# A change to a kernel

A Trainium2 kernel in raw Bass. Each change is traced through the code before it is run; then its result is given, and at the end why.

## The inputs

The reference program's inputs, by name, type and shape:

~~~text
L0_attn_x: float32 [1, 2048, 128]
L0_attn_Wq: float32 [128, 128]
L0_attn_bq: float32 [128]
L0_attn_Wk: float32 [128, 128]
L0_attn_bk: float32 [128]
L0_attn_Wv: float32 [128, 128]
L0_attn_bv: float32 [128]
L0_attn_Wo: float32 [128, 128]
L0_attn_bo: float32 [128]
L0_attn_U: float32 [8, 8]
L0_attn_V: float32 [8, 8]
L0_ffn_Wqkv: float32 [6, 128, 3072]
L0_ffn_q_scale: float32 [6, 64]
L0_ffn_k_scale: float32 [6, 64]
L0_ffn_Wo: float32 [6, 1024, 128]
L0_ffn_ln_g: float32 [6, 128]
L0_ffn_ln_b: float32 [6, 128]
L0_ffn_W1: float32 [6, 128, 682]
L0_ffn_b1: float32 [6, 682]
L0_ffn_W2: float32 [6, 341, 128]
L0_ffn_b2: float32 [6, 128]
~~~

## The kernel

This version passes the check below. Parts that the changes do not touch are left out, as marked.

~~~python
from contextlib import ExitStack
import numpy as np
import concourse.bass as bass
from concourse import mybir
F32 = mybir.dt.float32
BF16 = mybir.dt.bfloat16
F32R = mybir.dt.float32r
ALU = mybir.AluOpType
ACT = mybir.ActivationFunctionType
AX = mybir.AxisListType
P = 128
T = 2048
NT = T // P
CH = 512
NC = T // CH
# ... lines 16 to 19 left out
MAXROW = len(PAIRS) * HD
STACK = 64
VC = 32
DEPTH = 6
DH = 64
INNER = H * DH
WIN = 32
NP = H // 2
FF = int(P * 4 * 2 / 3)
FM = -(-FF // P)
FL = FF - (FM - 1) * P
NEG = -1.0e30
def tables():
# ... lines 33 to 36 left out
    base = (half.astype(np.float64) + 0.4 * DH) / (1.4 * DH)
    base = np.concatenate([base, base])
    local = (np.arange(T) % P - P // 2) / (WIN // 2)
    scale = base[None, :] ** local[:, None]
# ... lines 41 to 43 left out
    rot = np.stack([8.0 * lay(cos * scale), 8.0 * lay(sin * scale), lay(cos / scale), lay(sin / scale)], 1)
    carry = np.tile(base ** (P / (WIN // 2)), 2)[:, None]
# ... lines 46 to 49 left out
    ident = np.eye(P)
    f = lambda a: np.ascontiguousarray(a, dtype=np.float32)
    return {"rot": f(rot), "carry": f(carry), "mask": f(mask), "ident": f(ident)}
# ... lines 53 to 58 stand in the diff
EVERY = 5
CUTS = [(n, layer, slice(c, c + width)) for n, width, total in (("Wqkv", CH, 3 * INNER), ("W1", FF, 2 * FF))
        for layer in range(DEPTH) for c in range(0, total, width)]
V_BANKS = (5, 6, 7, 4)
SCALE = 1.0 / float(np.sqrt(np.float32(HD)))
SEMS = ("ld_id ld_tab ld_x0 ld_x1 ld_w ld_bd const zeroA idb lnA sqA rA_arg rA_ln rA_exp rA_fix fold_mm fold xT_mm xT skew z_mm z_hi z_rest z_mid z_sub z_low "
        "v_mm va ld_stack0 ld_stack1 ld_stack2 ld_stack3 sc_mm sc_max nm_max nm_T nm_part ld_max0 ld_max1 pr_mm E_out0 E_out1 E_out2 pv o_ev "
        "ld_o0 ld_o1 ld_cut cut st_cut "
        "ld_wqkv0 ld_wqkv1 ld_wqkv2 ld_wo ld_mask mask zeroB ld_gains0 ld_gains1 ld_w1 ld_w2 ld_cols0 ld_cols1 ld_rot0 ld_rot1 "
        "q_out k_out v_out qT_out0 qT_out1 kT_out0 kT_out1 oT_out y_out mean_out var_out up_out0 up_out1 up_out2 down_out att_out fin_out "
        "x_hi x_lo proj0 proj1 proj2 sq0 sq1 ss0 ss1 rB_arg rB_ln rB_exp rB_sq rB_t rB_f rB_r "
# ... lines 70 to 76 stand in the diff
    def wait_ge(self, sem, count):
        if count > self.top.get(sem.name, 0):
            self.e.wait_ge(sem, count)
# ... lines 80 to 100 stand in the diff
       "finish": "fin_out"}
def bank_users():
    users, last = {}, {}
    def take(stage, unit):
        if unit is not None:
            of = BANKS[stage][unit % 2]
            users[stage, unit] = [last[b] for b in of if b in last]
# ... lines 108 to 114 stand in the diff
        take("output", tile(u - 5))
# ... lines 116 to 130 stand in the diff
    for u in range(H * NT + AHEAD):
        for c in range(NC):
            if u >= AHEAD:
# ... lines 134 to 139 left out
def memory(nc, ctx, d):
# ... lines 141 to 144 left out
    m.x_rows = d["x"].rearrange("a (i p) d -> p (a i) d", p=P)
    def sb(c, n, shape, dt=F32):
        return c.enter_context(nc.sbuf_tensor(n, shape, dt))
    def ps(c, n, shape, dt=F32):
        return c.enter_context(nc.psum_tensor(n, shape, dt))
    m.stream = [sb(ctx, f"stream{i}", [P, T + 1]) for i in range(2)]
# ... lines 151 to 153 left out
    m.ones = sb(ctx, "ones", [P, P])
    m.carry = sb(ctx, "carry", [P, 1])
    m.mask_bf = sb(ctx, "mask_bf", [P, 2, NP, 2 * WIN], BF16)
    with ExitStack() as a:
# ... lines 158 to 176 left out
        m.PT = [sb(a, f"PT{i}", [P, CH]) for i in range(NPT)]
        m.w_raw_b, m.w_cut_b = sb(a, "w_raw_b", [P, CH]), sb(a, "w_cut_b", [P, 2, CH], F32R)
        m.o_h = [sb(a, f"o_h{i}", [P, CH]) for i in range(2)]
        m.S_ps = [ps(a, f"S_ps{i}", [P, 2, CH]) for i in range(2)]
        m.E_ps = [ps(a, f"E_ps{i}", [P, CH]) for i in range(3)]
        m.O_ps = ps(a, "O_ps", [P, CH])
        m.banks = [m.S_ps[0][:, 0, :], m.S_ps[0][:, 1, :], m.S_ps[1][:, 0, :], m.S_ps[1][:, 1, :], m.E_ps[0][:, :],
                   m.E_ps[1][:, :], m.E_ps[2][:, :], m.O_ps[:, :]]
    with ExitStack() as b:
        m.w_1 = sb(b, "w_1", [P, 2, 2 * FF], F32R)
        m.rot = [sb(b, f"rot{i}", [P, 4, DH]) for i in range(2)]
        m.x_cut = [sb(b, f"x_cut{i}", [P, 2, P], F32R) for i in range(2)]
        m.w_2, m.b_1, m.cols = sb(b, "w_2", [P, FM, P]), [sb(b, f"b_1{i}", [P, 2, FM]) for i in range(2)], [
            sb(b, f"cols{i}", [P, 3]) for i in range(2)]
# ... lines 191 to 204 left out
        m.mxB = sb(b, "mxB", [P, 3, H])
        m.o_T = sb(b, "o_T", [P, NP, P])
        m.xl, m.xl_cut = sb(b, "xl", [P, CH]), sb(b, "xl_cut", [P, 2, CH], F32R)
# ... lines 208 to 216 stand in the diff
    return m
def stack_rows(h, size):
    return slice(64 * (h % 2), 64 * (h % 2) + size)
def rows_of(h):
    return slice(h * HD, (h + 1) * HD)
def place(u):
    layer, i = divmod(u, NT)
    return layer, i, slice(i * P, (i + 1) * P)
def chunk_cols(g, skew=0):
    return slice(g * CH + skew, (g + 1) * CH + skew)
def mlp_width(k):
    return P if k < FM - 1 else FL
# ... lines 229 to 241 left out
class Banks:
    def __init__(self, m, s):
        self.m, self.s = m, s
    def one(self, stage, unit):
        b, = BANKS[stage][unit % 2]
        return self.m.ps[b // 2][:, b % 2, :]
    def two(self, stage, unit):
        return self.m.ps[BANKS[stage][unit % 2][0] // 2][:, :, :]
    def wait_free(self, w, stage, unit):
        for had, n in self.m.users[stage, unit]:
            w.wait_ge(self.s[OUT[had]], n + 1 - (CHUNKS - NC if had == "finish" else 0))
def wait_part_a(w, s):
    w.wait_ge(s["skew"], 2 * NC)
# ... lines 255 to 265 left out
def sync_a(e, w, m, s, d):
    for i in range(2):
        half = slice(i * NT // 2, (i + 1) * NT // 2)
        e.dma_start(m.x_tok[:, half, :], m.x_rows[:, half, :]).then_inc(s[f"ld_x{i}"], 16)
# ... lines 270 to 279 left out
    def stack(h):
        sl, base = h // 2 % 2, 64 * (h % 2)
        w.wait_ge(s["pr_mm"], 64 * (h - 3))
        w.wait_ge(s["zeroA"], 11)
        for part, done in enumerate(("z_hi", "z_mid", "z_low")):
# ... lines 285 to 290 left out
    def cut_weights(k):
        if 0 < k <= len(CUTS):
            n, layer, c = CUTS[k - 1]
# ... lines 294 to 296 left out
        if k < len(CUTS):
            n, layer, c = CUTS[k]
# ... lines 299 to 331 left out
def sync_b(e, w, m, s, d, out_rows):
# ... lines 333 to 345 left out
    def load_w1(n):
        for k in range(FM):
            w.wait_ge(s[f"up_mm{k}"], NC * n)
        for k in range(2):
            e.dma_start(m.w_1[:, k, :].bitcast(F32), m.cut_dram["W1"][k, n]).then_inc(s["ld_w1"], 16)
    def load_w2(n):
        w.wait_ge(s["down_mm"], NC * n)
        e.dma_start(m.w_2[:, 0:FM - 1, :], d["W2"][n][0:(FM - 1) * P, :].rearrange("(k p) n -> p k n", p=P)).then_inc(s["ld_w2"], 16)
        e.dma_start(m.w_2[0:FL, FM - 1, :], d["W2"][n][(FM - 1) * P:FF, :]).then_inc(s["ld_w2"], 16)
    def load_cols(n):
        b, cols, b_1, sem = d["b1"][n], m.cols[n % 2], m.b_1[n % 2], s[f"ld_cols{n % 2}"]
        w.wait_ge(s["down_out"], NC * (n - 1))
        for i in range(2):
            for k in range(FM):
                o, r = i * FF + k * P, mlp_width(k)
                e.dma_start(b_1[0:r, i, k:k + 1], b[o:o + r].rearrange("(p o) -> p o", o=1)).then_inc(sem, 16)
        for i, nme in enumerate(("ln_g", "ln_b", "b2")):
            e.dma_start(cols[:, i:i + 1], d[nme][n].rearrange("(p o) -> p o", o=1)).then_inc(sem, 16)
# ... lines 364 to 384 left out
    def load_sums():
        e.dma_start(m.sums[:, :], m.l_dram.rearrange("h (k c) -> (h k) c", k=P // H)).then_inc(s["ld_sums"], 16)
    def store_sums():
        w.wait_ge(s["sums_rec"], 1)
        e.dma_start(m.r_dram.rearrange("h (k c) -> (h k) c", k=P // H), m.sums[:, :]).then_inc(s["st_sums"], 16)
    def load_dense(g):
        w.wait_ge(s["st_sums"], 16)
        w.wait_ge(s["att_norm"], g)
        w.wait_ge(s["att_mm"], g)
        e.dma_start(m.y_part[:, :], m.y_dram[:, chunk_cols(g)]).then_inc(s["ld_att"], 16)
# ... lines 395 to 406 stand in the diff
    load_gains(0)
    load_sums()
# ... lines 409 to 415 stand in the diff
        if 0 < n < DEPTH and i == 0:
            load_qkv(n, 0)
        if tile(x - 3) is not None:
            shift_v(x - 3)
        if x == 8:
            store_sums()
# ... lines 422 to 428 stand in the diff
            load_wo(n)
# ... lines 430 to 436 stand in the diff
        if 0 < n < DEPTH and i == 0:
            load_qkv(n, 1)
        n, i = divmod(x - 7, NT)
        if 0 < n < DEPTH and i == 0:
            load_w1(n)
        n, i = divmod(x - 0, NT)
# ... lines 443 to 445 left out
            move_probs(x - 3)
        n, i = divmod(x, NT)
        if 0 <= n < DEPTH - 1 and i == NT // 2:
# ... lines 449 to 455 stand in the diff
        w.wait_ge(s["const"], 1 + i)
        e.memset(m.stream[i][64:P, 0:1], 0.0).then_inc(s["const"], 1)
    w.wait_ge(s["const"], 3)
    e.memset(m.bdV[:, :], 0.0).then_inc(s["zeroA"], 1)
    e.memset(m.bdU[:, :], 0.0).then_inc(s["zeroA"], 1)
    for h in range(4):
        rows = slice(64 * (h % 2) + 32, 64 * (h % 2) + STACK)
        w.wait_ge(s["zeroA"], 2 * h + 2)
        e.memset(m.QS[h // 2][rows, :], 0.0).then_inc(s["zeroA"], 1)
        w.wait_ge(s["zeroA"], 2 * h + 3)
        e.memset(m.KS[h // 2][rows, :], 1.0).then_inc(s["zeroA"], 1)
    w.wait_ge(s["zeroA"], 10)
    e.memset(m.va[:, :, :, :], 1.0).then_inc(s["zeroA"], 1)
    for g in range(NC):
        w.wait_ge(s["xT"], g + 1)
        w.wait_ge(s["zeroA"], 11)
        w.wait_ge(s["skew"], 2 * g)
        e.tensor_copy(m.stream[0][0:64, chunk_cols(g)], m.xn_T[0:64, chunk_cols(g)]).then_inc(s["skew"], 1)
        w.wait_ge(s["skew"], 2 * g + 1)
        e.tensor_copy(m.stream[0][64:P, chunk_cols(g, 1)], m.xn_T[64:P, chunk_cols(g)]).then_inc(s["skew"], 1)
    w.wait_ge(s["skew"], 2 * NC)
    for k, (n, layer, c) in enumerate(CUTS):
# ... lines 478 to 481 left out
        e.tensor_copy(hi, raw).then_inc(s["cut"], 1)
        w.wait_ge(s["cut"], 2 * k + 1)
        e.tensor_tensor(lo, raw, hi, ALU.subtract).then_inc(s["cut"], 1)
def gpsimd_b(e, w, m, s):
    view = lambda a: a.rearrange("p (h d) -> p h d", h=H)
    def low_x(u):
        if u is None:
            return
        layer, i, c = place(u)
        w.wait_ge(s["x_hi"], u + 1)
        e.tensor_tensor(m.x_cut[u % 2][:, 1, :], m.stream[0][:, c], m.x_cut[u % 2][:, 0, :], ALU.subtract).then_inc(s["x_lo"], 1)
    def scale_probs(u):
# ... lines 494 to 497 left out
        e.tensor_tensor(pb[:, :, :, :], pb[:, :, :, :],
                        m.mxB[:, 2, :].unsqueeze(1).unsqueeze(3).to_broadcast([P, 2, H, WIN]), ALU.mult).then_inc(s["pnorm"], 1)
    def rotary(u):
        if u is None:
            return
        layer, st = u // NT, u % 2
        w.wait_ge(s[f"ld_rot{st}"], 16 * (u // 2 + 1))
        w.wait_ge(s[f"ld_gains{layer % 2}"], 96 * (layer // 2 + 1))
# ... lines 506 to 509 left out
        e.tensor_tensor(m.rt[st][:, :, :], m.rot[st][:, :, :], m.gains[layer % 2][:, :, :], ALU.mult).then_inc(s["rt"], 1)
# ... lines 511 to 562 left out
def scalar_a(e, w, m, s, d):
# ... lines 564 to 579 left out
    def high_part(i, g):
        n = "qk"[i]
        w.wait_ge(s["z_mm"], NC * i + g + 1)
        e.activation(m.zp[n][:, 0, chunk_cols(g)], m.banks[(5 + NC * i + g) % 8], ACT.Identity,
                     bias=m.b_z["b" + n][:, 0:1]).then_inc(s["z_hi"], 1)
# ... lines 585 to 596 left out
        bank = m.banks[V_BANKS[g]]
# ... lines 598 to 620 left out
def scalar_b(e, w, m, s):
    banks = Banks(m, s)
# ... lines 623 to 629 left out
    def root_estimate(u):
# ... lines 631 to 638 left out
        e.activation(r[2][:, :], r[1][:, :], ACT.Exp, scale=-0.5).then_inc(s["rB_exp"], 1)
        w.wait_ge(s["rB_exp"], u + 1)
        e.activation(r[1][:, :], r[2][:, :], ACT.Square).then_inc(s["rB_sq"], 1)
    def turned_q(u, hf):
        if u is None:
            return
        bank = banks.one(f"q_turn{hf}", u).rearrange("p (a b) -> p a b", b=P)
        w.wait_ge(s[f"turn0{hf}"], u + 1)
        w.wait_ge(s["score_mm"], u)
        e.activation(m.q_T[:, 4 * hf:4 * hf + 4, :], bank, ACT.Copy).then_inc(s[f"qT_out{hf}"], 1)
    def turned_k(u, hf):
        if u is None:
            return
        bank = banks.one(f"k_turn{hf}", u).rearrange("p (a b) -> p a b", b=P)
        w.wait_ge(s[f"turn1{hf}"], u + 1)
        w.wait_ge(s["score_mm"], u - 1)
        w.wait_ge(s["zeroB"], 2)
        e.activation(m.k_T[u % 2][:, 4 * hf:4 * hf + 4, WIN:WIN + P], bank, ACT.Copy).then_inc(s["k_kept"], 1)
        w.wait_ge(s["score_mm"], u)
        w.wait_ge(s["ld_tab"], 16)
        e.activation(m.k_T[(u + 1) % 2][:, 4 * hf:4 * hf + 4, 0:WIN], bank[:, :, P - WIN:P], ACT.Copy,
                     scale=m.carry[:, 0:1]).then_inc(s[f"kT_out{hf}"], 1)
    def values_out(u):
# ... lines 662 to 665 left out
        e.activation(m.o_T[:, :, :].rearrange("p (g j) i -> p g (j i)", g=2), banks.two("values", u), ACT.Copy).then_inc(s["oT_out"], 1)
    def exponentials(u):
        if u is None:
            return
        pb, sc = m.pr[u % 2], banks.two("score", u).rearrange("p a (h w c) -> p (a h) w c", w=2, c=WIN)
        w.wait_ge(s["sm_max"], u + 1)
        w.wait_ge(s["pT"], u - 1)
        for h in range(H):
            a = e.activation(pb[:, :, h, :], sc[:, h, :, :], ACT.Exp, bias=m.mxB[:, 0, h:h + 1], scale=1.0)
        a.then_inc(s["smexp"], 1)
    def keep_v(u):
# ... lines 677 to 682 left out
        e.activation(m.v[u % NV][:, :].rearrange("p (a b) -> p a b", a=2), banks.two("v", u), ACT.Copy).then_inc(s["v_out"], 1)
    def high_x(u):
        if u is None:
            return
        layer, i, c = place(u)
        if layer:
            w.wait_ge(s["down_out"], (layer - 1) * NC + i // NC + 1)
        for j in range(3):
            w.wait_ge(s[f"proj{j}"], u - 1)
        e.activation(m.x_cut[u % 2][:, 0, :], m.stream[0][:, c], ACT.Copy).then_inc(s["x_hi"], 1)
# ... lines 693 to 736 stand in the diff
            w.wait_ge(s["up_out2"], c)
        if k == 1:
# ... lines 739 to 746 stand in the diff
        w.wait_ge(s["att_mm"], g + 1)
        e.activation(m.att[:, chunk_cols(g)], banks.one("att", g), ACT.Identity, bias=m.bo[:, 0:1]).then_inc(s["att_out"], 1)
    e.preload_act_table_set("natural_log_exp_and_others")
    wait_part_a(w, s)
    for u in range(FIRST, LAST):
        exponentials(tile(u - 4))
        squares(tile(u - 2), 1)
        turned_q(tile(u - 3), 0)
        turned_q(tile(u - 3), 1)
# ... lines 756 to 772 stand in the diff
def vector_a(e, w, m, s):
    mean, var = m.stat[:, 0, :], m.stat[:, 1, :]
    c, t, r = m.stat[:, 2, :], m.stat[:, 3, :], m.stat[:, 4, :]
    halves = [slice(i * NT // 2, (i + 1) * NT // 2) for i in range(2)]
    wide = lambda a: a.unsqueeze(2).to_broadcast([P, NT // 2, P])
    for i, hf in enumerate(halves):
        x = m.x_tok[:, hf, :]
        w.wait_ge(s[f"ld_x{i}"], 16)
        e.tensor_reduce(mean[:, hf], x, AX.X, ALU.add).then_inc(s["lnA"], 1)
        w.wait_ge(s["lnA"], 3 * i + 1)
        e.tensor_scalar(mean[:, hf], mean[:, hf], 1.0 / P, None, ALU.mult).then_inc(s["lnA"], 1)
        w.wait_ge(s["lnA"], 3 * i + 2)
        e.tensor_tensor(x, x, wide(mean[:, hf]), ALU.subtract).then_inc(s["lnA"], 1)
    for i, hf in enumerate(halves):
        w.wait_ge(s["sqA"], i + 1)
        e.tensor_reduce(var[:, hf], m.sq[:, hf, :], AX.X, ALU.add).then_inc(s["lnA"], 1)
    w.wait_ge(s["lnA"], 8)
    e.tensor_scalar(c, var, 1.0 / P, 1e-5, ALU.mult, ALU.add).then_inc(s["rA_arg"], 1)
    w.wait_ge(s["rA_exp"], 1)
    e.tensor_tensor(t, r, r, ALU.mult).then_inc(s["rA_fix"], 1)
    w.wait_ge(s["rA_fix"], 1)
    e.scalar_tensor_tensor(out=t, in0=t, scalar=-0.5, in1=c, op0=ALU.mult, op1=ALU.mult).then_inc(s["rA_fix"], 1)
    w.wait_ge(s["rA_fix"], 2)
    e.scalar_tensor_tensor(out=r, in0=t, scalar=1.5, in1=r, op0=ALU.add, op1=ALU.mult).then_inc(s["rA_fix"], 1)
    w.wait_ge(s["rA_fix"], 3)
    for i, hf in enumerate(halves):
        e.tensor_tensor(m.sq[:, hf, :], m.x_tok[:, hf, :], wide(r[:, hf]), ALU.mult).then_inc(s["lnA"], 1)
    for i, n in enumerate(("Wq", "Wk", "Wv")):
        w.wait_ge(s["fold_mm"], i + 1)
        e.tensor_scalar(m.w_z[n][:, :], m.banks[i + 1][:, 0:P], SCALE if i == 0 else 1.0, None, ALU.mult).then_inc(s["fold"], 1)
    for i, n in enumerate(("bq", "bk")):
        w.wait_ge(s["fold_mm"], i + 4)
        e.tensor_scalar(m.b_z[n][:, :], m.banks[i + 4][:, 0:1], SCALE if i == 0 else 1.0, None, ALU.mult).then_inc(s["fold"], 1)
# ... lines 806 to 812 left out
    e.tensor_tensor(m.bo[:, :], m.bo[:, :], m.banks[0][:, 0:1], ALU.add).then_inc(s["fold"], 1)
    def high_rest(i, g):
        n, c = "qk"[i], chunk_cols(g)
        w.wait_ge(s["z_hi"], NC * i + g + 1)
        e.scalar_tensor_tensor(out=m.z[n][:, c], in0=m.banks[(5 + NC * i + g) % 8], scalar=m.b_z["b" + n][:, 0:1],
                               in1=m.zp[n][:, 0, c], op0=ALU.add, op1=ALU.subtract).then_inc(s["z_rest"], 1)
    def low_part(i, g):
        n, c = "qk"[i], chunk_cols(g)
        w.wait_ge(s["z_mid"], NC * i + g + 1)
        e.tensor_tensor(m.z[n][:, c], m.z[n][:, c], m.zp[n][:, 1, c], ALU.subtract).then_inc(s["z_sub"], 1)
# ... lines 823 to 853 left out
def vector_b(e, w, m, s):
    banks = Banks(m, s)
# ... lines 856 to 870 left out
    def rotate_cos(u, i):
# ... lines 872 to 878 left out
        e.tensor_tensor(view(m.tcs[u % 2][i][:, :]), raw, wide(m.rt[u % 2][:, 2 * i, :], DH), ALU.mult).then_inc(s[f"rot{n}_c"], 1)
    def rotate_sin(u, i):
# ... lines 881 to 888 left out
        e.tensor_tensor(ts[:, :, 0:half], raw[:, :, half:DH], wide(sn[:, 0:half], half), ALU.mult).then_inc(s[f"rot{n}_s"], 1)
        e.tensor_tensor(ts[:, :, half:DH], raw[:, :, 0:half], wide(sn[:, half:DH], half), ALU.mult).then_inc(s[f"{n}_out"], 1)
    def wait_x(layer, g):
        if layer:
            w.wait_ge(s["down_out"], (layer - 1) * NC + g + 1)
# ... lines 894 to 900 left out
    def maxima(u):
# ... lines 902 to 905 left out
        e.tensor_reduce(m.mxB[:, 0, :], banks.two("score", u).rearrange("p a (b c) -> p (a b) c", c=2 * WIN), AX.X, ALU.max,
                        negate=True).then_inc(s["sm_max"], 1)
    def prob_sums(u):
# ... lines 909 to 911 left out
        e.tensor_reduce(m.mxB[:, 1, :], m.pr[u % 2][:, :, :, :].rearrange("p w h c -> p h w c"), AX.XY, ALU.add).then_inc(s["sm_sum"], 1)
# ... lines 913 to 918 left out
    def residual_1(u):
        if u is None:
            return
        layer, i, c = place(u)
        o, bank = slice(c.start + 1, c.stop + 1), banks.one("output", u)
        w.wait_ge(s["y_mm"], u + 1)
        wait_x(layer, i // NC)
        wait_x(layer, min(i // NC + 1, NC - 1))
        e.tensor_tensor(m.stream[1][0:64, c], bank[0:64, 0:P], m.stream[0][0:64, c], ALU.add)
        e.tensor_tensor(m.stream[1][64:P, o], bank[64:P, 0:P], m.stream[0][64:P, o], ALU.add).then_inc(s["y_out"], 1)
# ... lines 929 to 1008 stand in the diff
    def dense_norm(g):
        if g is None:
            return
        w.wait_ge(s["ld_att"], 16 * (H + 1) * (g + 1))
        e.tensor_tensor(m.y_part[:, :], m.y_part[:, :], m.r_part[:, :], ALU.mult).then_inc(s["att_norm"], 1)
    wait_part_a(w, s)
    w.wait_ge(s["ld_mask"], 16)
# ... lines 1016 to 1048 stand in the diff
    for i, n in enumerate(("Wq", "Wk", "Wv")):
        e.matmul(m.banks[1 + i][:, 0:P], m.w_raw[n][:, :], m.bdV[:, :], start=True, stop=True).then_inc(s["fold_mm"], 1)
    for i, n in enumerate(("bq", "bk", "bv")):
        e.matmul(m.banks[4 + i][:, 0:1], m.bdV[:, :], m.b_col[n][:, :], start=True, stop=True).then_inc(s["fold_mm"], 1)
# ... lines 1053 to 1063 left out
    for i, n in enumerate(("Wq", "Wk")):
        for g in range(NC):
# ... lines 1066 to 1068 left out
            e.matmul(m.banks[(5 + NC * i + g) % 8], m.w_z[n][:, :], m.xn_T[:, chunk_cols(g)], start=True, stop=True).then_inc(s["z_mm"], 1)
    for g in range(NC):
        bank = m.banks[V_BANKS[g]]
        w.wait_ge(s["z_rest"], 2 * NC if g == NC - 1 else g + 1)
        for j in range(4):
            i, c = 4 * g + j, slice(j * P, (j + 1) * P)
            mm = e.matmul(bank[:, c], m.xn_T[:, i * P:(i + 1) * P], m.w_z["Wv"][:, :], start=(j == 0), stop=True, skip_group_check=True)
        mm.then_inc(s["v_mm"], 1)
    w.wait_ge(s["z_rest"], NC)
    turns = ExpTurns(m, s)
    def scores(h, i, hf):
        n, sl, rows = (h * NT + i) * 2 + hf, h // 2 % 2, stack_rows(h, MAXROW)
        w.wait_ge(s[f"ld_stack{h % 4}"], 32 * len(PAIRS) * (h // 4 + 1))
        w.wait_ge(s["sc_max"], n - 1)
        for c in range(2):
            k = (2 * hf + c) * CH
            mm = e.matmul(m.S_ps[n % 2][:, c, :], m.QS[sl][rows, i * P:(i + 1) * P], m.KS[sl][rows, k:k + CH],
                          start=True, stop=True)
        mm.then_inc(s["sc_mm"], 1)
    def probs(h, j, c):
        n, sl, rows = (h * NT + j) * NC + c, h // 2 % 2, stack_rows(h, STACK)
# ... lines 1090 to 1121 left out
def tensor_b(e, w, m, s):
    banks = Banks(m, s)
    def cut_product(bank, left, right):
        e.matmul(bank, left[0], right[0], start=True, stop=False)
        e.matmul(bank, left[0], right[1], start=False, stop=False)
        return e.matmul(bank, left[1], right[0], start=False, stop=True)
    def project(u, which):
        if u is None:
            return
        bank, xc = banks.two("qkv"[which], u), m.x_cut[u % 2]
# ... lines 1132 to 1135 left out
        for hf in range(2):
            o = which * INNER + hf * CH
            mm = cut_product(bank[:, hf, :], [xc[:, k, :] for k in range(2)], [m.w_qkv[:, k, o:o + CH] for k in range(2)])
        mm.then_inc(s[f"proj{which}"], 1)
    def turn(u, i, hf):
# ... lines 1141 to 1143 left out
        bank = banks.one(name, u).rearrange("p (a b) -> p a b", b=P)
# ... lines 1145 to 1149 left out
        t.then_inc(s[f"turn{i}{hf}"], 1)
    def score(u):
        if u is None:
            return
        bank, kt = banks.two("score", u).rearrange("p a (b c) -> p a b c", c=2 * WIN), m.k_T[u % 2]
# ... lines 1155 to 1163 left out
        for p in range(NP):
            for par in range(2):
                r = slice(DH * par, DH * (par + 1))
                for q in range(P // WIN):
                    mm = e.matmul(bank[WIN * q:WIN * (q + 1), par, p, :], m.q_T[r, p, WIN * q:WIN * (q + 1)],
                                  kt[r, p, WIN * q:WIN * q + 2 * WIN], start=False, stop=True, skip_group_check=True)
        mm.then_inc(s["score_mm"], 1)
    def values(u):
        if u is None:
            return
        bank = banks.two("values", u).rearrange("p g (j a b i) -> p (g j) a b i", a=2, b=2, i=WIN)
# ... lines 1175 to 1178 left out
        for j in range(NP):
            for b, v in enumerate((m.vs[u % 2], m.v[u % NV])):
                for par in range(2):
                    at, d = slice(DH * par, DH * (par + 1)), (2 * j + par) * DH
                    mm = e.matmul(bank[at, j, :, b, :], v[:, d:d + DH], m.xy[u % 2][:, b, :, par * NP + j, :],
                                  start=(b == 0 and j % (NP // 2) == 0), stop=True, skip_group_check=True)
        mm.then_inc(s["pv_mm"], 1)
    def output(u):
        if u is None:
            return
        bank = banks.one("output", u)
# ... lines 1190 to 1192 left out
        for p in range(NP):
            mm = e.matmul(bank[:, 0:P], m.w_o[:, p, :], m.o_T[:, p, :], start=(p == 0), stop=(p == NP - 1))
        mm.then_inc(s["y_mm"], 1)
# ... lines 1196 to 1232 stand in the diff
            return
        w.wait_ge(s["att_norm"], g + 1)
        banks.wait_free(w, "att", g)
        e.matmul(banks.one("att", g), m.w_out[:, :], m.y_part[:, :], start=True, stop=True).then_inc(s["att_mm"], 1)
    def finish(c):
# ... lines 1238 to 1252 stand in the diff
        output(tile(u - 5))
# ... lines 1254 to 1268 stand in the diff
        s = {n: ctx.enter_context(nc.semaphore(n)) for n in SEMS}
        block = ctx.enter_context(nc.Block())
        @block.sync
# ... lines 1272 to 1314 left out
~~~

## The check

Each version is built for the chip and then run in the instruction-level simulator with its race detector on. The run must end, and the outputs must be finite and agree with the reference within bounds. A version can fail by a data race, a semaphore race, a deadlock, NaN or inf, wrong values, a read of memory that it has not written, or a refusal by the build. The simulator fills memory that was never written with NaN and refuses most reads of bytes that still belong to an earlier tile.

## Change 1, to the kernel above

~~~diff
--- before.py
+++ after.py
@@ -53,6 +53,7 @@
 END = DEPTH * NT
 CHUNKS = DEPTH * NC
 FIRST, LAST = 0, END + 17
+CLOSE = END + 4
 AHEAD = NT + 3
 NPT = 8
 NV = 4
@@ -70,7 +71,7 @@
         "rt rotq_c rotq_s rotq q_scaled rotk_c rotk_s rotk k_scaled turn00 turn01 turn10 turn11 k_kept "
         "score_mm sm_max smexp sm_sum sm_rec pnorm pT shift0 shift1 moved0 moved1 pv_mm y_mm "
         "mean_mm lnsq var_mm rL_ln rL_exp rL_sq rL_fix rL_x ln_x xl_hi xl_gain xl_lo up_mm0 up_mm1 up_mm2 gelu0 gelu1 gelu2 down_mm "
-        "ld_sums sums_rec st_sums ld_att att_norm att_mm ld_x_c fin_sum fin_T st_out").split()
+        "ld_sums sums_rec st_sums ld_att att_norm att_mm ld_x_c0 ld_x_c1 fin_sum fin_T st_out").split()
 class Waiter:
     def __init__(self, e):
         self.e, self.top = e, {}
@@ -80,21 +81,38 @@
             self.top[sem.name] = count
 def tile(x):
     return x if 0 <= x < END else None
-def chunk(x):
+def piece(x):
+    if x == END - 2:
+        return CHUNKS - 1
+    if x == END - 1:
+        return CHUNKS
     c, r = divmod(x - 3, 4)
-    return c if r == 0 and 0 <= c < CHUNKS else None
+    return c if r == 0 and 0 <= c < CHUNKS - 1 else None
+def up_piece(x):
+    if piece(x) == CHUNKS - 2:
+        return None
+    return CHUNKS - 2 if piece(x - 1) == CHUNKS - 2 else piece(x)
+def chunk_of(p):
+    return min(p, CHUNKS - 1)
+def part_of(p):
+    return slice(0, CH) if p < CHUNKS - 1 else slice(0, CH // 2) if p == CHUNKS - 1 else slice(CH // 2, CH)
+def piece_cols(p, skew=0):
+    part, base = part_of(p), chunk_of(p) % NC * CH + skew
+    return slice(base + part.start, base + part.stop)
+def tiles_done(p):
+    return 4 * chunk_of(p) + part_of(p).stop // P
 def dense_turn(x):
     g, r = divmod(x - 22, 8)
     return g if r == 0 and 0 <= g < NC else None
 def late(x):
-    c = chunk(x)
-    return c if c is not None and c >= CHUNKS - NC else None
+    p = piece(x)
+    return p if p is not None and p >= CHUNKS - NC else None
 BANKS = {"q": ((4, 5), (4, 5)), "k": ((2, 3), (2, 3)), "v": ((0, 1), (4, 5)),
          "q_turn0": ((4,), (4,)), "q_turn1": ((1,), (5,)), "k_turn0": ((6,), (6,)),
          "k_turn1": ((0,), (7,)), "values": ((6, 7), (6, 7)), "output": ((7,), (7,)),
          "score": ((0, 1), (0, 1)), "mean": ((7,), (7,)), "var": ((4,), (4,)),
          "up0": ((4, 5), (4, 5)), "up1": ((2, 3), (2, 3)), "up2": ((6, 7), (6, 7)),
-         "down": ((6,), (6,)), "att": ((7,), (5,)), "finish": ((7,), (7,))}
+         "down": ((6,), (6,)), "att": ((7,), (5,)), "finish": ((4,), (4,))}
 OUT = {"q": "q_out", "k": "k_out", "v": "v_out", "q_turn0": "qT_out0", "q_turn1": "qT_out1", "k_turn0": "kT_out0", "k_turn1": "kT_out1",
        "values": "oT_out", "output": "y_out", "score": "smexp",
        "mean": "mean_out", "var": "var_out", "up0": "up_out0", "up1": "up_out1", "up2": "up_out2", "down": "down_out", "att": "att_out",
@@ -108,7 +126,6 @@
             last.update({b: (stage, unit) for b in of})
     for u in range(FIRST, LAST):
         take("score", tile(u - 3))
-        take("finish", late(u - 12))
         take("q", tile(u - 1))
         take("values", tile(u - 5))
         take("k", tile(u - 1))
@@ -116,15 +133,16 @@
         take("k_turn0", tile(u - 2))
         take("q_turn0", tile(u - 2))
         take("q_turn1", tile(u - 2))
-        take("mean", chunk(u - 5))
+        take("mean", piece(u - 5))
         take("k_turn1", tile(u - 2))
         take("v", tile(u - 1))
-        take("up0", chunk(u - 8))
-        take("up2", chunk(u - 8))
-        take("var", chunk(u - 6))
-        take("down", chunk(u - 10))
+        take("var", piece(u - 6))
+        take("up0", up_piece(u - 8))
+        take("up2", up_piece(u - 8))
+        take("down", piece(u - 10))
         take("att", dense_turn(u))
-        take("up1", chunk(u - 8))
+        take("up1", up_piece(u - 8))
+        take("finish", late(u - 12))
     return users
 def exp_turns():
     e = {}
@@ -208,9 +226,10 @@
         m.lnb, m.lnv, m.lnr = sb(b, "lnb", [P, CH]), sb(b, "lnv", [P, CH]), sb(b, "lnr", [P, CH])
         m.hid = sb(b, "hid", [P, FM, CH])
         m.gel = [sb(b, f"gel{i}", [P, CH]) for i in range(2)]
-        m.x_c = sb(b, "x_c", [P, CH // P, P])
+        m.x_c = [sb(b, "x_c", [P, CH // P, P])]
         m.sums, m.y_part, m.r_part = sb(b, "sums", [P, H * T // P]), sb(b, "y_part", [P, CH]), sb(b, "r_part", [P, CH])
         m.att = sb(b, "att", [P, T])
+        m.x_c.append(m.y_part[:, :].rearrange("p (j f) -> p j f", f=P))
         m.ps = [ps(b, f"B_ps{i}", [P, 2, CH]) for i in range(4)]
     m.e_turn = exp_turns()
     m.users = bank_users()
@@ -395,12 +414,15 @@
         for h in range(H):
             e.dma_start(m.r_part[rows_of(h), :], m.r_dram[h:h + 1, chunk_cols(g)].to_broadcast([HD, CH])).then_inc(s["ld_att"], 16)
     def load_x(g):
-        w.wait_ge(s["st_out"], 16 * g)
-        e.dma_start(m.x_c[:, :, :], m.x_rows[:, 4 * g:4 * g + 4, :]).then_inc(s["ld_x_c"], 16)
+        w.wait_ge(s["att_mm"], NC)
+        w.wait_ge(s["st_out"], 16 * (g - 1))
+        e.dma_start(m.x_c[g % 2][:, :, :], m.x_rows[:, 4 * g:4 * g + 4, :]).then_inc(s[f"ld_x_c{g % 2}"], 16)
     def store_out(c):
-        g = c % NC
+        g, pt = c - (CHUNKS - NC), part_of(c)
+        k = pt.start // P, pt.stop // P
+        rows = 4 * min(g, NC - 1)
         w.wait_ge(s["fin_out"], g + 1)
-        e.dma_start(out_rows[:, 4 * g:4 * g + 4, :], m.x_c[:, :, :]).then_inc(s["st_out"], 16)
+        e.dma_start(out_rows[:, rows + k[0]:rows + k[1], :], m.x_c[min(g, NC - 1) % 2][:, k[0]:k[1], :]).then_inc(s["st_out"], 16)
     wait_part_a(w, s)
     e.dma_start(m.lnb[:, 0:4 * WIN], d["mask"].rearrange("p a b -> p (a b)")).then_inc(s["ld_mask"], 16)
     load_rot(0)
@@ -409,7 +431,7 @@
     load_w1(0)
     load_w2(0)
     load_cols(0)
-    for x in range(min(0, -1), END + 12):
+    for x in range(min(0, -1), END + 13):
         if 0 < x < END:
             load_rot(x)
         n, i = divmod(x - 0, NT)
@@ -422,7 +444,7 @@
         if dense_turn(x + 4) is not None:
             load_dense(dense_turn(x + 4))
         c = late(x - 8)
-        if c is not None:
+        if c is not None and c < CHUNKS:
             load_x(c % NC)
         n, i = divmod(x - 4, NT)
         if 0 < n < DEPTH and i == 0:
@@ -430,7 +452,7 @@
         n, i = divmod(x - 9, NT)
         if 0 < n < DEPTH and i == 0:
             load_w2(n)
-        c = late(x - 11)
+        c = late(x - 12)
         if c is not None:
             store_out(c)
         n, i = divmod(x - 0, NT)
@@ -449,7 +471,7 @@
             load_gains(n + 1)
         if 0 < n < DEPTH and i == 0:
             load_cols(n)
-    w.wait_ge(s["st_out"], 16 * NC)
+    w.wait_ge(s["st_out"], 16 * (NC + 1))
 def gpsimd_a(e, w, m, s):
     e.memset(m.ones[:, :], 1.0 / P).then_inc(s["const"], 1)
     for i in range(2):
@@ -693,44 +715,49 @@
     def deviation_squares(c):
         if c is None:
             return
+        pt = part_of(c)
         w.wait_ge(s["mean_out"], c + 1)
-        w.wait_ge(s["rL_fix"], c)
-        e.activation(m.lnb[:, :], m.xl[:, :], ACT.Square).then_inc(s["lnsq"], 1)
+        w.wait_ge(s["rL_fix"], chunk_of(c))
+        e.activation(m.lnb[:, pt], m.xl[:, pt], ACT.Square).then_inc(s["lnsq"], 1)
     def ln_root_estimate(c):
         if c is None:
             return
+        pt = part_of(c)
         w.wait_ge(s["var_out"], c + 1)
-        e.activation(m.lnb[:, :], m.lnv[:, :], ACT.Ln).then_inc(s["rL_ln"], 1)
+        e.activation(m.lnb[:, pt], m.lnv[:, pt], ACT.Ln).then_inc(s["rL_ln"], 1)
         w.wait_ge(s["rL_ln"], c + 1)
-        w.wait_ge(s["ln_x"], c)
-        e.activation(m.lnr[:, :], m.lnb[:, :], ACT.Exp, scale=-0.5).then_inc(s["rL_exp"], 1)
+        w.wait_ge(s["ln_x"], chunk_of(c))
+        e.activation(m.lnr[:, pt], m.lnb[:, pt], ACT.Exp, scale=-0.5).then_inc(s["rL_exp"], 1)
         w.wait_ge(s["rL_exp"], c + 1)
-        e.activation(m.lnb[:, :], m.lnr[:, :], ACT.Square).then_inc(s["rL_sq"], 1)
+        e.activation(m.lnb[:, pt], m.lnr[:, pt], ACT.Square).then_inc(s["rL_sq"], 1)
     def high_ln(c):
         if c is None:
             return
+        pt = part_of(c)
         w.wait_ge(s["ln_x"], c + 1)
-        n = c // NC
+        n = chunk_of(c) // NC
         cols = m.cols[n % 2]
         w.wait_ge(s[f"ld_cols{n % 2}"], 144 * (n // 2 + 1))
         for k in range(FM):
-            w.wait_ge(s[f"up_mm{k}"], c)
-        e.activation(m.xl_cut[:, 0, :], m.xl[:, :], ACT.Identity, bias=cols[:, 1:2], scale=cols[:, 0:1]).then_inc(s["xl_hi"], 1)
+            w.wait_ge(s[f"up_mm{k}"], chunk_of(c))
+        e.activation(m.xl_cut[:, 0, pt], m.xl[:, pt], ACT.Identity, bias=cols[:, 1:2], scale=cols[:, 0:1]).then_inc(s["xl_hi"], 1)
     def scale_shift(c):
         if c is None:
             return
-        cols = m.cols[c // NC % 2]
+        pt = part_of(c)
+        cols = m.cols[chunk_of(c) // NC % 2]
         w.wait_ge(s["xl_hi"], c + 1)
-        e.activation(m.xl[:, :], m.xl[:, :], ACT.Identity, bias=cols[:, 1:2], scale=cols[:, 0:1]).then_inc(s["xl_gain"], 1)
+        e.activation(m.xl[:, pt], m.xl[:, pt], ACT.Identity, bias=cols[:, 1:2], scale=cols[:, 0:1]).then_inc(s["xl_gain"], 1)
     def gelu_table(c):
-        if c is not None:
+        if c is not None and c < CHUNKS:
             e.preload_act_table_set("gelu_and_others")
     def root_table(c):
-        if c is not None:
+        if c is not None and c < CHUNKS - 1:
             e.preload_act_table_set("natural_log_exp_and_others")
     def gelu(c, k):
         if c is None:
             return
+        pt = part_of(c)
         r = mlp_width(k)
         w.wait_ge(s[f"up_mm{k}"], c + 1)
         if k == 0:
@@ -739,8 +766,8 @@
             w.wait_ge(s["up_out1"], c)
         if k == 2:
             w.wait_ge(s["up_out0"], c + 1)
-        e.activation(m.gel[k % 2][0:r, :], banks.two(f"up{k}", c)[0:r, 0, :], ACT.Gelu,
-                     bias=m.b_1[c // NC % 2][0:r, 1, k:k + 1]).then_inc(s[f"gelu{k}"], 1)
+        e.activation(m.gel[k % 2][0:r, pt], banks.two(f"up{k}", c)[0:r, 0, pt], ACT.Gelu,
+                     bias=m.b_1[chunk_of(c) // NC % 2][0:r, 1, k:k + 1]).then_inc(s[f"gelu{k}"], 1)
     def dense_output(g):
         if g is None:
             return
@@ -756,17 +783,17 @@
         turned_k(tile(u - 3), 0)
         turned_k(tile(u - 3), 1)
         keep_v(tile(u - 2))
-        deviation_squares(chunk(u - 6))
-        high_ln(chunk(u - 8))
-        ln_root_estimate(chunk(u - 7))
+        deviation_squares(piece(u - 6))
+        high_ln(piece(u - 8))
+        ln_root_estimate(piece(u - 7))
         dense_output(dense_turn(u - 1))
-        gelu_table(chunk(u - 9))
-        gelu(chunk(u - 9), 0)
+        gelu_table(up_piece(u - 9))
+        gelu(up_piece(u - 9), 0)
         high_x(tile(u))
-        gelu(chunk(u - 9), 1)
-        gelu(chunk(u - 9), 2)
-        root_table(chunk(u - 9))
-        scale_shift(chunk(u - 8))
+        gelu(up_piece(u - 9), 1)
+        gelu(up_piece(u - 9), 2)
+        root_table(up_piece(u - 9))
+        scale_shift(piece(u - 8))
         root_estimate(tile(u - 2))
         squares(tile(u - 1), 0)
         values_out(tile(u - 5))
@@ -929,80 +956,87 @@
     def deviation(c):
         if c is None:
             return
+        pt = part_of(c)
         w.wait_ge(s["mean_mm"], c + 1)
-        w.wait_ge(s["xl_lo"], c)
-        e.tensor_tensor(m.xl[:, :], m.stream[1][:, chunk_cols(c % NC)], banks.one("mean", c),
+        w.wait_ge(s["xl_lo"], chunk_of(c))
+        e.tensor_tensor(m.xl[:, pt], m.stream[1][:, piece_cols(c)], banks.one("mean", c)[:, pt],
                         ALU.subtract).then_inc(s["mean_out"], 1)
     def add_epsilon(c):
         if c is None:
             return
+        pt = part_of(c)
         w.wait_ge(s["var_mm"], c + 1)
-        w.wait_ge(s["ln_x"], c)
-        e.tensor_scalar(m.lnv[:, :], banks.one("var", c), 1e-5, None, ALU.add).then_inc(s["var_out"], 1)
+        w.wait_ge(s["ln_x"], chunk_of(c))
+        e.tensor_scalar(m.lnv[:, pt], banks.one("var", c)[:, pt], 1e-5, None, ALU.add).then_inc(s["var_out"], 1)
     def first_scale(c):
         if c is None:
             return
+        pt = part_of(c)
         w.wait_ge(s["rL_exp"], c + 1)
         w.wait_ge(s["lnsq"], c + 1)
-        e.tensor_tensor(m.xl[:, :], m.xl[:, :], m.lnr[:, :], ALU.mult).then_inc(s["rL_x"], 1)
+        e.tensor_tensor(m.xl[:, pt], m.xl[:, pt], m.lnr[:, pt], ALU.mult).then_inc(s["rL_x"], 1)
     def ln_root_slope(c):
         if c is None:
             return
+        pt = part_of(c)
         w.wait_ge(s["rL_sq"], c + 1)
-        e.scalar_tensor_tensor(out=m.lnv[:, :], in0=m.lnb[:, :], scalar=-0.5, in1=m.lnv[:, :], op0=ALU.mult,
+        e.scalar_tensor_tensor(out=m.lnv[:, pt], in0=m.lnb[:, pt], scalar=-0.5, in1=m.lnv[:, pt], op0=ALU.mult,
                                op1=ALU.mult).then_inc(s["rL_fix"], 1)
     def ln_root_fix(c):
         if c is None:
             return
+        pt = part_of(c)
         w.wait_ge(s["rL_x"], c + 1)
         w.wait_ge(s["rL_fix"], c + 1)
-        e.scalar_tensor_tensor(out=m.xl[:, :], in0=m.lnv[:, :], scalar=1.5, in1=m.xl[:, :], op0=ALU.add,
+        e.scalar_tensor_tensor(out=m.xl[:, pt], in0=m.lnv[:, pt], scalar=1.5, in1=m.xl[:, pt], op0=ALU.add,
                                op1=ALU.mult).then_inc(s["ln_x"], 1)
     def low_ln(c):
         if c is None:
             return
+        pt = part_of(c)
         w.wait_ge(s["xl_gain"], c + 1)
         for k in range(FM):
-            w.wait_ge(s[f"up_mm{k}"], c)
-        e.tensor_tensor(m.xl_cut[:, 1, :], m.xl[:, :], m.xl_cut[:, 0, :], ALU.subtract).then_inc(s["xl_lo"], 1)
+            w.wait_ge(s[f"up_mm{k}"], chunk_of(c))
+        e.tensor_tensor(m.xl_cut[:, 1, pt], m.xl[:, pt], m.xl_cut[:, 0, pt], ALU.subtract).then_inc(s["xl_lo"], 1)
     def gated(c, k):
         if c is None:
             return
-        r, bank = mlp_width(k), banks.two(f"up{k}", c)
+        r, bank, pt = mlp_width(k), banks.two(f"up{k}", c), part_of(c)
         w.wait_ge(s[f"gelu{k}"], c + 1)
-        w.wait_ge(s["down_mm"], c)
-        e.scalar_tensor_tensor(out=m.hid[0:r, k, :], in0=bank[0:r, 1, :], scalar=m.b_1[c // NC % 2][0:r, 0, k:k + 1],
-                               in1=m.gel[k % 2][0:r, :], op0=ALU.add, op1=ALU.mult).then_inc(s[f"up_out{k}"], 1)
+        w.wait_ge(s["down_mm"], chunk_of(c))
+        e.scalar_tensor_tensor(out=m.hid[0:r, k, pt], in0=bank[0:r, 1, pt], scalar=m.b_1[chunk_of(c) // NC % 2][0:r, 0, k:k + 1],
+                               in1=m.gel[k % 2][0:r, pt], op0=ALU.add, op1=ALU.mult).then_inc(s[f"up_out{k}"], 1)
     def residual_2(c):
         if c is None:
             return
-        layer, g = divmod(c, NC)
-        bank, cols = banks.one("down", c), m.cols[layer % 2]
+        layer, g = divmod(chunk_of(c), NC)
+        bank, cols = banks.one("down", c)[:, part_of(c)], m.cols[layer % 2]
         w.wait_ge(s["down_mm"], c + 1)
         w.wait_ge(s["x_hi"], layer * NT + min(4 * g + 4, NT - 1) + 1)
         w.wait_ge(s["x_lo"], layer * NT + min(4 * g + 4, NT - 1) + 1)
-        w.wait_ge(s["y_out"], 4 * c + 4)
-        e.scalar_tensor_tensor(out=m.stream[0][0:64, chunk_cols(g)], in0=bank[0:64, :], scalar=cols[0:64, 2:3],
-                               in1=m.stream[1][0:64, chunk_cols(g)], op0=ALU.add, op1=ALU.add)
-        e.scalar_tensor_tensor(out=m.stream[0][64:P, chunk_cols(g, 1)], in0=bank[64:P, :], scalar=cols[64:P, 2:3],
-                               in1=m.stream[1][64:P, chunk_cols(g, 1)], op0=ALU.add,
+        w.wait_ge(s["y_out"], tiles_done(c))
+        e.scalar_tensor_tensor(out=m.stream[0][0:64, piece_cols(c)], in0=bank[0:64, :], scalar=cols[0:64, 2:3],
+                               in1=m.stream[1][0:64, piece_cols(c)], op0=ALU.add, op1=ALU.add)
+        e.scalar_tensor_tensor(out=m.stream[0][64:P, piece_cols(c, 1)], in0=bank[64:P, :], scalar=cols[64:P, 2:3],
+                               in1=m.stream[1][64:P, piece_cols(c, 1)], op0=ALU.add,
                                op1=ALU.add).then_inc(s["down_out"], 1)
     def final_sum(c):
         if c is None:
             return
-        g = c % NC
-        ac = m.att[:, chunk_cols(g)]
+        g = c - (CHUNKS - NC)
+        ac = m.att[:, piece_cols(c)]
         w.wait_ge(s["down_out"], c + 1)
-        w.wait_ge(s["att_out"], g + 1)
-        e.tensor_tensor(ac[0:64, :], ac[0:64, :], m.stream[0][0:64, chunk_cols(g)], ALU.add)
-        e.tensor_tensor(ac[64:P, :], ac[64:P, :], m.stream[0][64:P, chunk_cols(g, 1)], ALU.add).then_inc(s["fin_sum"], 1)
+        w.wait_ge(s["att_out"], min(g, NC - 1) + 1)
+        e.tensor_tensor(ac[0:64, :], ac[0:64, :], m.stream[0][0:64, piece_cols(c)], ALU.add)
+        e.tensor_tensor(ac[64:P, :], ac[64:P, :], m.stream[0][64:P, piece_cols(c, 1)], ALU.add).then_inc(s["fin_sum"], 1)
     def final_add(c):
         if c is None:
             return
-        xc = m.x_c[:, :, :]
-        w.wait_ge(s["fin_T"], c % NC + 1)
-        w.wait_ge(s["ld_x_c"], 16 * (c % NC + 1))
-        e.tensor_tensor(xc, banks.one("finish", c).rearrange("p (j f) -> p j f", f=P), xc, ALU.add).then_inc(s["fin_out"], 1)
+        g, pt = c - (CHUNKS - NC), part_of(c)
+        xc = m.x_c[min(g, NC - 1) % 2][:, pt.start // P:pt.stop // P, :]
+        w.wait_ge(s["fin_T"], g + 1)
+        w.wait_ge(s[f"ld_x_c{min(g, NC - 1) % 2}"], 16 * (min(g, NC - 1) // 2 + 1))
+        e.tensor_tensor(xc, banks.one("finish", c)[:, pt].rearrange("p (j f) -> p j f", f=P), xc, ALU.add).then_inc(s["fin_out"], 1)
     def sums_reciprocal():
         w.wait_ge(s["ld_sums"], 16)
         e.reciprocal(m.sums[:, :], m.sums[:, :]).then_inc(s["sums_rec"], 1)
@@ -1016,33 +1050,40 @@
     e.tensor_copy(m.mask_bf[:, :, :, :], m.lnb[:, 0:4 * WIN].rearrange("p (a b) -> p a b", a=2).unsqueeze(2).to_broadcast(
         [P, 2, NP, 2 * WIN])).then_inc(s["mask"], 1)
     for u in range(FIRST, LAST):
-        gated(chunk(u - 9), 2)
-        final_sum(late(u - 11))
-        ln_root_slope(chunk(u - 7))
+        gated(up_piece(u - 9), 2)
+        if u <= CLOSE:
+            ln_root_slope(piece(u - 7))
         maxima(tile(u - 3))
         rotate_cos(tile(u - 1), 0)
         square_sums(tile(u - 1), 0)
         rotate_sin(tile(u - 1), 0)
-        ln_root_fix(chunk(u - 7))
+        if u <= CLOSE:
+            ln_root_fix(piece(u - 7))
         residual_1(tile(u - 5))
         prob_sums(tile(u - 3))
-        low_ln(chunk(u - 8))
+        final_sum(late(u - 11))
+        low_ln(piece(u - 8))
         rotate_cos(tile(u - 1), 1)
         prob_reciprocals(tile(u - 3))
         rotate_sin(tile(u - 1), 1)
         if u == 6:
             sums_reciprocal()
         dense_norm(dense_turn(u))
-        final_add(late(u - 11))
         square_sums(tile(u - 1), 1)
         root_argument(tile(u - 1))
-        gated(chunk(u - 8), 0)
-        gated(chunk(u - 8), 1)
-        deviation(chunk(u - 5))
-        add_epsilon(chunk(u - 6))
+        deviation(piece(u - 5))
+        add_epsilon(piece(u - 6))
+        final_add(late(u - 12))
+        gated(up_piece(u - 8), 0)
+        gated(up_piece(u - 8), 1)
         blocks(tile(u - 3))
-        residual_2(chunk(u - 10))
-        first_scale(chunk(u - 6))
+        if u >= CLOSE:
+            first_scale(piece(u - 6))
+            ln_root_slope(piece(u - 6))
+            ln_root_fix(piece(u - 6))
+        residual_2(piece(u - 10))
+        if u < CLOSE:
+            first_scale(piece(u - 6))
 def tensor_a(e, w, m, s):
     w.wait_ge(s["ld_w"], 128)
     w.wait_ge(s["ld_bd"], 512)
@@ -1196,37 +1237,37 @@
     def mean(c):
         if c is None:
             return
-        layer, g = divmod(c, NC)
-        w.wait_ge(s["y_out"], 4 * c + 4)
+        w.wait_ge(s["y_out"], tiles_done(c))
         banks.wait_free(w, "mean", c)
-        e.matmul(banks.one("mean", c), m.ones[:, :], m.stream[1][:, chunk_cols(g)], start=True,
+        e.matmul(banks.one("mean", c)[:, part_of(c)], m.ones[:, :], m.stream[1][:, piece_cols(c)], start=True,
                  stop=True).then_inc(s["mean_mm"], 1)
     def variance(c):
         if c is None:
             return
+        pt = part_of(c)
         w.wait_ge(s["lnsq"], c + 1)
         banks.wait_free(w, "var", c)
-        e.matmul(banks.one("var", c), m.ones[:, :], m.lnb[:, :], start=True, stop=True).then_inc(s["var_mm"], 1)
+        e.matmul(banks.one("var", c)[:, pt], m.ones[:, :], m.lnb[:, pt], start=True, stop=True).then_inc(s["var_mm"], 1)
     def up_product(c, k):
         if c is None:
             return
-        bank, r = banks.two(f"up{k}", c), mlp_width(k)
+        bank, r, pt = banks.two(f"up{k}", c), mlp_width(k), part_of(c)
         w.wait_ge(s["xl_lo"], c + 1)
-        w.wait_ge(s["ld_w1"], 32 * (c // NC + 1))
+        w.wait_ge(s["ld_w1"], 32 * (chunk_of(c) // NC + 1))
         banks.wait_free(w, f"up{k}", c)
         for hf, o in ((0, FF + k * P), (1, k * P)):
-            mm = cut_product(bank[0:r, hf, :], [m.w_1[:, i, o:o + r] for i in range(2)], [m.xl_cut[:, i, :] for i in range(2)])
+            mm = cut_product(bank[0:r, hf, pt], [m.w_1[:, i, o:o + r] for i in range(2)], [m.xl_cut[:, i, pt] for i in range(2)])
         mm.then_inc(s[f"up_mm{k}"], 1)
     def down_product(c):
         if c is None:
             return
         for k in range(FM):
             w.wait_ge(s[f"up_out{k}"], c + 1)
-        w.wait_ge(s["ld_w2"], 32 * (c // NC + 1))
+        w.wait_ge(s["ld_w2"], 32 * (chunk_of(c) // NC + 1))
         banks.wait_free(w, "down", c)
         for k in range(FM):
             r = mlp_width(k)
-            mm = e.matmul(banks.one("down", c), m.w_2[0:r, k, :], m.hid[0:r, k, :], start=(k == 0), stop=(k == FM - 1))
+            mm = e.matmul(banks.one("down", c)[:, part_of(c)], m.w_2[0:r, k, :], m.hid[0:r, k, part_of(c)], start=(k == 0), stop=(k == FM - 1))
         mm.then_inc(s["down_mm"], 1)
     def dense_output(g):
         if g is None:
@@ -1238,15 +1279,14 @@
         if c is None:
             return
         bank = banks.one("finish", c).rearrange("p (j f) -> p j f", f=P)
-        w.wait_ge(s["fin_sum"], c % NC + 1)
+        w.wait_ge(s["fin_sum"], c - (CHUNKS - NC) + 1)
         banks.wait_free(w, "finish", c)
-        for j in range(CH // P):
-            o = c % NC * CH + j * P
+        for j in range(part_of(c).start // P, part_of(c).stop // P):
+            o = chunk_of(c) % NC * CH + j * P
             t = e.transpose(bank[:, j, :], m.att[:, o:o + P], m.ident[:, :])
         t.then_inc(s["fin_T"], 1)
     for u in range(FIRST, LAST):
         score(tile(u - 3))
-        finish(late(u - 12))
         project(tile(u - 1), 0)
         values(tile(u - 5))
         project(tile(u - 1), 1)
@@ -1254,15 +1294,16 @@
         turn(tile(u - 2), 1, 0)
         turn(tile(u - 2), 0, 0)
         turn(tile(u - 2), 0, 1)
-        mean(chunk(u - 5))
+        mean(piece(u - 5))
         turn(tile(u - 2), 1, 1)
         project(tile(u - 1), 2)
-        up_product(chunk(u - 8), 0)
-        up_product(chunk(u - 8), 2)
-        variance(chunk(u - 6))
-        down_product(chunk(u - 10))
+        variance(piece(u - 6))
+        up_product(up_piece(u - 8), 0)
+        up_product(up_piece(u - 8), 2)
+        down_product(piece(u - 10))
         dense_output(dense_turn(u))
-        up_product(chunk(u - 8), 1)
+        up_product(up_piece(u - 8), 1)
+        finish(late(u - 12))
 def build(nc, d, out):
     with ExitStack() as ctx:
         m = memory(nc, ctx, d)
~~~

### Trace

1. Hunks in order.
   - `CLOSE = END + 4`.
   - Semaphore `ld_x_c` becomes `ld_x_c0`/`ld_x_c1`.
   - `chunk` becomes `piece`/`up_piece` with column helpers. `finish` moves from bank 7 to bank 4.
   - `bank_users`: `finish` moves to the end of a turn, and `var` goes ahead of `up0`.
   - Memory: `m.x_c` becomes a list whose second entry is a view of `y_part`.
   - Sync: `load_x`, `store_out`, the loop end, the last wait count.
   - Scalar: part-wide column slices, table guards, `up_piece` for the gelus.
   - Vector: part-wide slices; `final_sum` and `final_add` move; `final_add` shifts from `late(u - 11)` to `late(u - 12)` and now stands before the two `gated` calls; a new tail from `CLOSE`.
   - Tensor: part-wide slices, `variance` before `up_product`, `finish` last in the turn.

2. Constants. T=2048 and CH=512 give NC=4. NT=16 and DEPTH=6 give END=96, CHUNKS=24, CLOSE=100, LAST=113. `piece` gives p at x=4p+3 for p up to 22 (x=91), then 23 at x=94 and 24 at x=95. `up_piece` is the same except that p22 moves from x=91 to x=92. `late` gives 20 at x=83, 21 at 87, 22 at 91, 23 at 94, 24 at 95.

3. Half pieces: does `mean` of p23 read columns not yet written? `tiles_done(23)` is 4*23+2=94, so tile 93 is done. It covers token columns to 1792, and the upper rows are one column further on. The read is columns 1536 to 1791. `w.wait_ge(s["y_out"], tiles_done(c))` closes it.

4. `xl` reuse: does `deviation(23)` at u=99 overwrite p22's `xl`? It waits `xl_lo` at 23, which `low_ln(22)` raises at u=99, earlier in the same vector turn. `high_ln(22)` and `scale_shift(22)`, both readers, precede that through `xl_gain`. No overwrite there.

5. The tail at u=100: can the vector engine wait for something behind itself? `first_scale(23)` waits `rL_exp` at 24, from the scalar engine's u=101 turn. Before it, that turn runs `deviation_squares(24)`, which needs `mean_out` at 25: `deviation(24)`, issued earlier in vector turn 100. `ln_root_estimate(23)` needs `var_out` at 24, also issued earlier in vector turn 100. No cycle in this part.

6. `finish` on bank 4, first trip. Tensor turn u=95 calls `finish(late(83))`, which is p20, after `up_product(up_piece(u - 8), 1)`. In that turn `up_piece(87)` is 21, as `piece(87)` = 84/4 = 21 and neither special case applies. So p21's up products are issued in the turn just before `finish(20)`.

7. Which user does `finish(20)` wait for? In `bank_users` at u=95, `take("up0", up_piece(u - 8))` records ("up0", 21) on banks 4 and 5. After it come `up2` (6, 7), `down` with `piece(85)`, which is None, `att` with `dense_turn(95)`, which is None (73 is not a multiple of 8), and `up1` (2, 3). None takes bank 4. Thus `users["finish", 20]` is [("up0", 21)], and `wait_free` asks for `up_out0` >= 22.

8. Has the tensor queue met that count already, so that `Waiter` skips it? Outside `wait_free`, the earliest call for 22 is in `down_product(21)`, at u=97. Another `wait_free` could ask for it only after ("up0", 21) was recorded, so from this turn on, and no later `take` before `finish` uses bank 4 or 5. The wait is emitted.

9. Who raises `up_out0` to 22? Only `gated(c, 0)` with `.then_inc(s[f"up_out{k}"], 1)`, once per piece from 0, so the 22nd comes from `gated(21, 0)`. Vector turn u=95 calls it as `gated(up_piece(u - 8), 0)`, x=87.

10. What stands before it on the vector queue? The printed order is `deviation`, `add_epsilon`, `final_add(late(u - 12))`, then `gated(up_piece(u - 8), 0)`. At u=95 `late(83)` is 20, so `final_add(20)` is issued first. It has g=0 and waits `w.wait_ge(s["fin_T"], g + 1)`, that is `fin_T` >= 1.

11. Can `fin_T` be 1 without `finish(20)`? Its only increment is `t.then_inc(s["fin_T"], 1)` in `finish`, and p20 is the first late piece. The transposes that carry it stand behind the wait of step 7. So:
    - tensor: `finish(20)` waits `up_out0` 22;
    - vector: `gated(21, 0)`, which gives it, stands behind `final_add(20)`;
    - vector: `final_add(20)` waits `fin_T` 1, which `finish(20)` gives.
    
    The Trainium skill's tensor engine page states that VectorE's queue is strict FIFO, and a wait at its head holds what follows. The two engines block each other.

12. Could another increment break the ring? Neither the scalar engine's `gelu(21, 0)` at u=96 nor the sync engine writes `up_out0` or `fin_T`. `ld_x_c0` is a further wait of `final_add` and releases nothing. Before the change `finish` used bank 7 at the head of the turn, ahead of that turn's up products. The new bank together with the new order makes the ring.

13. Remaining places, briefly. The `y_part` view is loaded after `att_mm` reaches NC, its last reader, so the load is safe. `store_out` runs to x=107 (95+12), within `range(..., END + 13)`. The final `st_out` of 16*5 matches five stores.

14. Weighing. Nothing found earlier in the run is a race or a bad read. The ring of step 11 depends on no timing: both waits sit in fixed program order and neither count can come from elsewhere. The forecast is a deadlock at turn u=95, with the tensor engine at `finish(20)` and the vector engine at `final_add(20)`.

Verdict before the run: it deadlocks (chance of passing: 3 in 100).

### Result

The version deadlocked.

~~~text
DeadlockException: Deadlock detected!
simulate(): machine quiescent with 45 timeline(s) still parked — deadlock:
  core 0 I-13569: parked on SemWait { wait: SyncWait { sync_type: semaphore, id: 176, ant_name: Some("up_out0"), wait_mode: sem_ge_imm, wait_value: Some(22), wait_reg: None }, receive_overhead_ns: 8 }
  core 0 I-19089: parked on SemWait { wait: SyncWait { sync_type: semaphore, id: 253, ant_name: Some("fin_T"), wait_mode: sem_ge_imm, wait_value: Some(1), wait_reg: None }, receive_overhead_ns: 11 }
  core 0 I-2374: parked on SemWait { wait: SyncWait { sync_type: semaphore, id: 181, ant_name: Some("fin_out"), wait_mode: sem_ge_imm, wait_value: Some(1), wait_reg: None }, receive_overhead_ns: 0 }
  core 0 I-39267: parked on SemWait { wait: SyncWait { sync_type: semaphore, id: 176, ant_name: Some("up_out0"), wait_mode: sem_ge_imm, wait_value: Some(22), wait_reg: None }, receive_overhead_ns: 29 }
[cut]
~~~

## Trying a fix

Step 11 found this fault. `up_out0` 22 is the wait of `finish(20)` and also of `gelu(21, 2)`; `fin_T` 1 belongs to `final_add(20)`, and `fin_out` 1 fits `store_out(20)`. The list is cut. At u=103 `finish(22)` and `gated(24, 0)` would form the same ring. Moving `final_add` behind both `gated` calls serves both turns.

~~~diff
--- before.py
+++ after.py
@@ -1074,7 +1074,7 @@
         deviation(piece(u - 5))
         add_epsilon(piece(u - 6))
-        final_add(late(u - 12))
         gated(up_piece(u - 8), 0)
         gated(up_piece(u - 8), 1)
+        final_add(late(u - 12))
         blocks(tile(u - 3))
         if u >= CLOSE:
~~~

`gated(21, 0)` and `gated(24, 0)` now precede the additions whose transposes wait for them. Their gelus need only up products issued ahead of `finish`, so both rings open. At u=96 the next user of bank 4 waits for `fin_out` 1, which `final_add(20)` still gives in turn 95. No count or space changes. The risk is a fault in the half pieces or the `y_part` view, hidden so far by the deadlock; the printed waits there hold up. Chance of passing: 86 in 100.

The patched version passed the check.

The run confirms that both rings are open and that the half pieces and the `y_part` view pass with them; no chip ran it. It cures the fault. At u=95 and u=103 `final_add` now waits behind the two `gated` calls. Issuing `finish` ahead of the up products should also open both rings, but takes back part of the change; it was not run. "need only up products" is false: `gelu` also has `w.wait_ge(s["up_out2"], c)` for k=0 and `w.wait_ge(s["up_out1"], c)` for k=1; both counts come from `gated` calls that stand earlier on the vector queue. The claim about `fin_out` 1 at u=96 rests on `bank_users`, which gives bank 4 to `project(95, 0)`; the wait itself stands in left-out lines of `project`.

## Why change 1 failed

The deciding rule is program order on each queue: a wait for a bank is safe only if the instruction that frees the bank does not stand behind something that needs the waiter's result. It comes from the code and from the Trainium skill's tensor engine page, which calls VectorE strict FIFO and keeps matmuls in program order. Before the change, `finish` used bank 7 ahead of that turn's up products. A chip would hang too; not run.

The trace in hindsight. The forecast was right, and by the real cause. Steps 6 to 11 decided it. Step 1's "now stands before the two `gated` calls" describes a position that already held before the change; step 12 names what really differed, the bank and the turn order of `finish`. The trace did not follow the second ring, at u=103; the patched version opens it too. The result settles step 8's question whether `Waiter` might skip the wait: it was emitted.

To carry over. When a PSUM bank's user is moved to another bank or later in a turn, recompute which earlier user its free-wait names, and check that the consumer of its result does not stand on an in-order queue ahead of the instruction that frees the bank.
